# A change to a kernel

A Trainium2 kernel in Tile. Each change is traced through the code before it is run; then its result is given, and at the end why.

## The kernel

This version passes the check below. Parts that the changes do not touch are left out, as marked.

~~~python
import itertools
from contextlib import ExitStack
import concourse.bass as bass
import concourse.tile as tile
from concourse import mybir
from concourse.masks import make_identity
from concourse._compat import with_exitstack
F32 = mybir.dt.float32
BF16 = mybir.dt.bfloat16
FP8 = mybir.dt.float8e4
I32 = mybir.dt.int32
U8 = mybir.dt.uint8
# ... lines 13 to 15 left out
PSUM = bass.MemoryType.PSUM
P = 128
# ... lines 18 to 22 left out
def kernel_body(
# ... lines 24 to 38 left out
    e_bhh: bass.AP,
    n_wih: bass.AP,
    n_whh: bass.AP,
    n_bih: bass.AP,
    n_bhh: bass.AP,
    neigh_w: bass.AP,
    lin_w: bass.AP,
    out: bass.AP,
):
    nc = tc.nc
    N, F = x.shape
    NT = -(-N // P)
    FC = F // P
    HD = a1.shape[0] // 2
    H = F // HD
    K = gat_w.shape[0]
    GT = 4
    CB = 4
    W = GT * P
    CT = 32
# ... lines 59 to 70 stand in the diff
        return tc.tile_pool(name=name, bufs=bufs, reuse_waits="tile", **kw)
    const = ctx.enter_context(tc.tile_pool(name="const", bufs=1))
    xpool = ctx.enter_context(tc.tile_pool(name="xpool", bufs=1))
    small = ctx.enter_context(tc.tile_pool(name="small", bufs=4))
    dram = ctx.enter_context(tc.tile_pool(name="dram", bufs=1, space=bass.MemoryType.DRAM))
    ident = const.tile([P, P], F32, name="ident")
    make_identity(nc, ident)
    offdiag = const.tile([P, P], F32, name="offdiag")
    nc.vector.tensor_scalar(offdiag, ident, -1.0, 1.0, ALU.mult, ALU.add)
    offdiag_h = const.tile([P, P], BF16, name="offdiag_h")
    nc.vector.tensor_copy(offdiag_h, offdiag)
    neg_half = const.tile([P, 1], F32, name="neg_half")
    nc.gpsimd.memset(neg_half, -0.5)
# ... lines 84 to 98 stand in the diff
    st = xpool.tile([P, NT, 2, K], F32, name="st")
    e_col = xpool.tile([P, NT, K], F32, name="e_col")
    def moments(src, n):
        bst = small.tile([P, 6], F32, tag="bn_st", name="bn_st")
        nc.vector.bn_stats(bst[:n], src[:n])
        mv = small.tile([P, 2], F32, tag="bn_mv", name="bn_mv", bufs=12)
        nc.vector.bn_aggr(mv[:n], bst[:n])
        rstd = small.tile([P, 1], F32, tag="bn_rs", name="bn_rs", bufs=12)
        nc.vector.tensor_scalar(rstd[:n], mv[:n, 1:2], EPS, None, ALU.add)
        nc.gpsimd.tensor_tensor(rstd[:n], rstd[:n], neg_half[:n], ALU.pow)
        return mv[:n, 0:1], rstd[:n]
    def layernorm(dst, src, n):
        mean, rs = moments(src, n)
        nc.vector.tensor_scalar(dst[:n], src[:n], mean, rs, ALU.subtract, ALU.mult)
    def transposed(ps, pool, src, n, tag):
        pt = ps.tile([P, 4, P], F32, tag="tr", name="tr")
        for f in range(FC):
            nc.tensor.transpose(pt[:, f, :n], src[:n, f * P : (f + 1) * P], ident[:n, :n])
        dst = pool.tile([P, FC, P], F32, tag=tag, name=tag)
        nc.scalar.copy(dst[:, :, :n], pt[:, :FC, :n])
        return dst
    def rows_of_columns(ps, dst, col, n):
        m = dst.shape[1]
        pt = ps.tile([P, 4, P], F32, tag="tr", name="tr")
# ... lines 123 to 132 left out
    def load_block(pool, lo, hi, b, bufs):
        c0, c1 = blocks[b]
        s = pool if bufs is None else pool.tile([P, CB, W], F32, tag="blk", name="blk", bufs=bufs)
        for t in range(lo, hi):
            n, at = sz(t), (t - lo) * P
            nc.sync.dma_start(s[:, : c1 - c0, at : at + n], adj_t[t, :, c0:c1, :n])
            if c0 <= t < c1:
                d = s[:, t - c0, at : at + n]
                nc.gpsimd.tensor_tensor(d, d, offdiag[:, :n], ALU.mult)
        return s
# ... lines 143 to 145 left out
    def weights(pool, name, w, queue=nc.sync):
        wt = pool.tile([P, w.shape[0] // P, w.shape[1]], F32, name=name)
        queue.dma_start(wt, w.rearrange("(c p) j -> p c j", p=P))
        return wt
    def layer2_end(ps, pool, lwn, t, y):
        n = sz(t)
        xt = transposed(ps, pool, y, n, "xt")
        pz = ps.tile([P, 2 * F], F32, tag="pz", name="pz")
        for f in range(FC):
            nc.tensor.matmul(pz[:n], xt[:, f, :n], lwn[:, f, :], start=(f == 0), stop=(f == FC - 1))
        nc.scalar.copy(h3[t][:n], pz[:n, F:])
        nc.vector.tensor_tensor(y[:n], y[:n], pz[:n, :F], ALU.add)
        nc.gpsimd.dma_start(y3_d[t], y[:n])
    def gru_columns(pool, b, bih, bhh):
        raw = pool.tile([P, 2, 3 * FC], F32, tag="braw", name="braw", bufs=2)
        for i, src in enumerate((bih, bhh)):
            nc.scalar.dma_start(raw[:, i], src.rearrange("(c p) -> p c", p=P))
        nc.vector.tensor_tensor(raw[:, 0, : 2 * FC], raw[:, 0, : 2 * FC], raw[:, 1, : 2 * FC], ALU.add)
        nc.vector.tensor_scalar(
            b[:, 0:2].rearrange("p a c -> p (a c)"), raw[:, 0, : 2 * FC], 0.5, None, ALU.mult
# ... lines 166 to 180 stand in the diff
        w = width(lo, hi)
        acc = [ps_s.tile([P, W], F32, tag="s", name="s") for f in range(FC)]
        for bi, (c0, c1) in enumerate(blocks):
            s = load_block(*((eblk, lo, hi, bi, 4) if loads % 5 else (early, lo, hi, bi, None)))
            loads += 1
            for c2 in range(c0, c1, 2):
                for f in range(FC):
                    for c in range(c2, min(c2 + 2, c1)):
                        nc.tensor.matmul(
                            acc[f][:, :w], xs[c][:, f * P : (f + 1) * P], s[:, c - c0, :w],
                            start=(c == 0), stop=(c == NT - 1),
                        )
                yield c2
        supt = eblk.tile([P, FC, W], F32, tag="supt", name="supt", bufs=2)
        for f in range(FC):
            nc.scalar.copy(supt[:, f, :w], acc[f][:, :w])
        edges.append((g, supt))
    uw = const.tile([P, FC, K], F32, name="uw")
    lwn_d = dram.tile([P, FC, 2 * F], F32, name="lwn_d")
    def load_lwn(pool):
        lwn = pool.tile([P, FC, 2 * F], F32, name="lwn", bufs=1)
        nc.sync.dma_start(lwn, lwn_d)
        return lwn
    b_edge, b_node = (const.tile([P, 4, FC], F32, name=f"bcol{i}") for i in range(2))
    negative = const.tile([P, NT], F32, name="negative")
    nc.gpsimd.memset(negative, 0.0)
    TILES = P // CT
# ... lines 208 to 220 left out
    if True:
# ... lines 222 to 230 left out
        if True:
            def load_fall(dst, g, queue):
                at, w = spans[g][0] * P, width(*spans[g])
                off = at - spans[g - g % 2][0] * P
                queue.dma_start(dst[:, :, off : off + w], bcast_rows(fall_d, at, w))
            def layer1_projection(pool, t):
                n = sz(t)
                xt = transposed(ps_t, pool, xs[t], n, "xt")
# ... lines 239 to 251 left out
                pf = ps_t.tile([P, 4, P], F32, tag="tr", name="pf")
# ... lines 253 to 261 left out
            with pool("l0", 2) as l0:
# ... lines 263 to 280 left out
                with pool("prep", side="right") as prep:
                    a1_b = prep.tile([P, 2 * HD], F32, name="a1_b")
                    nc.scalar.dma_start(a1_b, bcast(a1, 2 * HD))
                    for f in range(FC):
                        for s in range(2):
                            tmp = prep.tile([P, H, HD], F32, tag="t1", name="t1")
# ... lines 287 to 292 left out
                            at = s * (H + F)
                            nc.vector.tensor_reduce(w1_a[:, f, at : at + H], tmp, AX.X, ALU.add)
                    for k in range(K):
                        wk = weights(prep, f"wk{k}", gat_w[k], nc.scalar)
# ... lines 297 to 305 left out
                    accs = [ps_acc.tile([P, 512], F32, tag="acc", name="acc") for _ in range(ahead)]
# ... lines 307 to 324 left out
                    acc = ps_acc.tile([P, 512], F32, tag="acc", name="acc")
# ... lines 326 to 333 left out
                    for o in range(FC):
                        pt = ps_t.tile([P, 4, P], F32, tag="tr", name="pt")
# ... lines 336 to 338 left out
                    for i in range(FC):
                        pt = ps_m.tile([P, 2 * F], F32, tag="pm", name="pt")
# ... lines 341 to 354 left out
                for t in range(ahead + 1, NT):
                    s = load_strip(l0, t)
                    last, acc = acc, ps_acc.tile([P, 512], F32, tag="acc", name="acc")
# ... lines 358 to 364 left out
            if True:
                banks = [range(g, min(g + TILES, len(spans))) for g in range(0, len(spans), TILES)]
# ... lines 367 to 373 left out
                def edge_part(t, m):
                    for b, w, acc in zip(banks, bw, pu):
                        for j, g in enumerate(b):
                            at = spans[g][0] * P
# ... lines 378 to 381 left out
                def edge_logits(pool, rows):
                    evs = rows.tile([P, len(banks), W], F32, tag="supt", name="evs", bufs=2)
                    for b, w, acc in zip(banks, bw, pu):
                        full = len(b) * CT
                        parts = pool.tile([P, W], F32, tag="parts", name="parts")
                        nc.scalar.copy(parts[:full, :w], acc[:full, :w])
                        pe = ps_t.tile([P, 4, P], F32, tag="tr", name="pe").rearrange("p i q -> p (i q)")
                        nc.tensor.matmul(
                            pe[: K * TILES, :w], add_parts[:full].rearrange("p k j -> p (k j)"), parts[:full, :w],
                            start=True, stop=True,
                        )
                        ev = evs[: K * TILES, b.start // TILES]
                        nc.scalar.copy(ev[:, :w], pe[: K * TILES, :w])
                        nc.vector.scalar_tensor_tensor(ev[:, :w], ev[:, :w], ALPHA, ev[:, :w], ALU.mult, ALU.max)
                        pc = ps_t.tile([P, 4, P], F32, tag="tr", name="pc")
                        for i in range(w // P):
                            nc.tensor.transpose(
                                pc[:, i, : K * TILES], ev[:, i * P : (i + 1) * P], ident[: K * TILES, : K * TILES]
# ... lines 400 to 406 stand in the diff
                            )
                def layer1_end(pool, t, s, sums, dens):
                    n = sz(t)
                    at = (t - [lo for lo, hi in spans if hi > t][0]) * P
                    pt = ps_t.tile([P, 4, P], F32, tag="tr", name="tr")
                    for q in range(H // 2):
                        nc.tensor.transpose(pt[:n, q, :], sums[q][s][:, at : at + n], ident)
                    nc.tensor.transpose(pt[:n, H // 2, :], dens[s][:, at : at + n], ident)
                    nc.gpsimd.tensor_tensor(xs[t][:n], xs[t][:n], beta_b[:n], ALU.add)
                    yield
                    rden = small.tile([P, H // 2, 2], F32, tag="rdenh", name="rdenh")
                    totals = pt[:n, H // 2, :].rearrange("p (q i c) -> p q i c", i=2, c=CT)[:, :, :, CT - 1]
                    if s == 0:
                        nc.vector.reciprocal(rden[:n], totals)
                    else:
                        for q in range(H // 2):
                            nc.vector.reciprocal(rden[:n, q], totals[:, q ^ s])
                    o = pool.tile([P, F], F32, tag="o", name="o", bufs=len(ended))
                    nc.vector.tensor_tensor(
                        o[:n].rearrange("p (h d) -> p h d", d=HD),
                        pt[:n, : H // 2, :].rearrange("p q (i d) -> p (q i) d", d=HD),
                        rden[:n].rearrange("p q i -> p (q i)")[:, :, None].to_broadcast([n, H, HD]),
                        ALU.mult,
                    )
                    mean, rs = moments(o, n)
                    nc.vector.scalar_tensor_tensor(o[:n], o[:n], mean, gamma_b[:n], ALU.subtract, ALU.mult)
                    yield
                    nc.vector.scalar_tensor_tensor(o[:n], o[:n], rs, xs[t][:n], ALU.mult, ALU.add)
                    mean, rs = moments(o, n)
                    yield
                    nc.vector.tensor_scalar(xs[t][:n], o[:n], mean, rs, ALU.subtract, ALU.mult)
                def mask_row(m, t):
                    nc.scalar.copy(m[:, :N], mask[:, t, :])
# ... lines 440 to 448 stand in the diff
                    nc.vector.tensor_tensor(own, own, offdiag_h[:n, :n], ALU.mult)
                    pm = ps_t.tile([P, 4, P], F32, tag="tr", name="pm")
                    for f in range(FC):
                        nc.tensor.matmul(
                            pm[:n, 0, :K], xt[:, f, :n], uw[:, f, :], start=(f == 0), stop=(f == FC - 1)
                        )
                    u = small.tile([P, K], F32, tag="u", name="u")
                    nc.scalar.copy(u[:n], pm[:n, 0, :K])
                    left = u[:n]
                    for i in range(3):
                        part = u_parts[:n, t, i * K : (i + 1) * K]
                        split.tensor_copy(part, left)
                        if i < 2:
                            r = small.tile([P, K], F32, tag="u_left", name="u_left")
                            split.tensor_tensor(r[:n], left, part, ALU.subtract)
                            left = r[:n]
                    for _ in range(gap):
                        yield
# ... lines 467 to 480 left out
                for g in range(0, len(spans), 2):
                    segs = spans[g : g + 2]
                    at, w = segs[0][0] * P, width(segs[0][0], segs[-1][1])
                    if g >= 4:
                        falls.append(fallp.tile([P, H, 2 * W], F32, tag="fall_b", name="fall_b"))
# ... lines 486 to 490 left out
                    def step(c):
# ... lines 492 to 498 left out
                        if q == 1 and c % 2 == 0 and c // 2 < len(halves):
                            t = ended[c // 2][0]
                            rows = two_rows[t % 2]
# ... lines 502 to 507 left out
                    for q in range(H // 2):
                        acc = [ps_acc.tile([P, W], F32, tag="acc", name="acc") for _ in segs]
                        den = ps_acc.tile([P, W], F32, tag="acc", name="den")
# ... lines 511 to 539 left out
                        got = []
# ... lines 541 to 549 left out
                def more(n):
# ... lines 551 to 568 left out
                ends = [layer1_end(tail, *a) for a in ended]
# ... lines 570 to 581 left out
            pt = ps_t.tile([P, 4, P], F32, tag="tr", name="pl")
# ... lines 583 to 587 left out
    def gru_t(ps, pool, dst, xt_in, ht, w, wih, whh, b):
        for j in range(FC):
            got = {}
            for i, nm in enumerate(("r", "z", "h", "n")):
                lo = min(i, 2) * F + j * P
                terms = []
                if nm != "n":
                    terms += [(whh[:, f, lo : lo + P], ht[:, f, :w]) for f in range(FC)]
                if nm != "h":
                    terms += [(wih[:, f, lo : lo + P], xt_in[:, f, :w]) for f in range(FC)]
                g = ps.tile([P, W], F32, tag="gate", name="gate")
                for q, (lt, rt) in enumerate(terms):
                    nc.tensor.matmul(g[:, :w], lt, rt, start=(q == 0), stop=(q == len(terms) - 1))
                if nm == "n":
                    got[nm] = g
                else:
                    s = pool.tile([P, W], F32, tag=f"g_{nm}", name=f"g_{nm}")
                    nc.scalar.activation(
                        s[:, :w], g[:, :w], AF.Identity if nm == "h" else AF.Tanh,
                        scale=0.5, bias=b[:, i, j : j + 1],
                    )
                    got[nm] = s
            r, z, h, n = got["r"][:, :w], got["z"][:, :w], got["h"][:, :w], got["n"][:, :w]
            nc.vector.scalar_tensor_tensor(r, r, 1.0, h, ALU.add, ALU.mult)
            nc.vector.tensor_tensor(r, r, n, ALU.add)
            nc.scalar.activation(r, r, AF.Tanh, bias=b[:, 3, j : j + 1])
            nc.vector.tensor_tensor(h, ht[:, j, :w], r, ALU.subtract)
            nc.vector.scalar_tensor_tensor(z, z, 1.0, h, ALU.add, ALU.mult)
            nc.vector.scalar_tensor_tensor(dst[:, j, :w], z, 0.5, r, ALU.mult, ALU.add)
    def store_stats(ps, pool, lo, hi):
        at, w = lo * P, width(lo, hi)
        pt = ps.tile([P, 4, P], F32, tag="tr", name="pst")
        for t in range(lo, hi):
            n = sz(t)
            nc.tensor.transpose(
                pt[: 2 * K, t - lo, :n], st[:n, t].rearrange("p i k -> p (i k)"), ident[:n, :n]
# ... lines 624 to 630 stand in the diff
        with (
            pool("e_rows", side="right") as rows,
            pool("ps_e", 1, space=PSUM) as ps_e,
            pool("ps_g", 4, space=PSUM) as ps_g,
        ):
            nc.vector.reciprocal(rdeg, rdeg)
# ... lines 637 to 663 stand in the diff
                nc.vector.scalar_tensor_tensor(
                    dtmp[:n, :n], blk, 1.0, ident[:n, :n], ALU.mult, ALU.mult, accum_out=diag[:n, t : t + 1]
                )
                nc.vector.tensor_tensor(blk, blk, offdiag[:n, :n], ALU.mult)
                none = rows.tile([P, N], BF16, tag="none", name="none", bufs=2)
                nc.vector.tensor_scalar(none[:n], a[:n], 0.0, NEG_INF, ALU.is_equal, ALU.mult)
                for k in range(K):
                    z = rows.tile([P, N], F32, tag="z", name="z", bufs=3)
                    nc.vector.tensor_tensor_reduce(
                        out=z[:n], in0=e_b[:n, k, :], in1=none[:n], scale=-1.0, scalar=HIGHEST,
                        op0=ALU.add, op1=ALU.min, accum_out=st[:n, t, 0, k : k + 1],
                    )
                    den = small.tile([P, 1], F32, tag="den", name="den")
                    nc.scalar.activation(
                        z[:n], z[:n], AF.Exp, scale=-1.0, bias=st[:n, t, 0, k : k + 1], accum_out=den[:n]
# ... lines 679 to 801 stand in the diff
                n = sz(t)
                s = load_strip(l3, t)
                o = l3.tile([P, F], F32, tag="o", name="o")
                nc.sync.dma_start(o[:n], y3_d[t])
                acc = ps_3.tile([P, 512], F32, tag="acc", name="acc")
                strip_matmul(acc[:n, :F], s, n, lambda c: h3[c])
                nc.vector.scalar_tensor_tensor(
                    o[:n], acc[:n, :F], rdeg[:n, t : t + 1], o[:n], ALU.mult, ALU.add
                )
                layernorm(o, o, n)
                nc.gpsimd.dma_start(out[t * P : t * P + n, :], o[:n])
    layer3()
    def layer2_signed():
        TG = 4
        groups = [range(g, min(g + TG, NT)) for g in range(0, NT, TG)]
        stack = ExitStack()
        work = stack.enter_context(tc.tile_pool(name="work", bufs=2))
        keep = stack.enter_context(tc.tile_pool(name="l2keep", bufs=1))
        gwork = stack.enter_context(tc.tile_pool(name="gwork", bufs=1))
        ps_acc = stack.enter_context(tc.tile_pool(name="ps_acc", bufs=2, space=PSUM))
        ps_t = stack.enter_context(tc.tile_pool(name="ps_t", bufs=1, space=PSUM))
        ps_m = stack.enter_context(tc.tile_pool(name="ps_m", bufs=1, space=PSUM))
        edge_d = [dram.tile([sz(t), F], F32, name=f"edge{t}") for t in range(NT)]
        def attend(acc, p, n, rhs, ptp):
            for g in groups:
                pt = ps_t.tile([P, TG, P], F32, tag="tr", name="tr")
                sb = ptp.tile([P, TG, P], F32, tag="pt", name="pt", bufs=2)
# ... lines 829 to 835 left out
        def gru(pool, xt_in, ht, h, n, w):
            wih, whh, bias = w
            rz = ps_m.tile([P, 2 * F], F32, tag="rz", name="rz")
            nh = ps_m.tile([P, 2 * F], F32, tag="nh", name="nh")
            terms = [(xt_in[:, f, :n], wih[:, f, :]) for f in range(FC)]
# ... lines 841 to 864 left out
        def gru_weights(pool, wih, whh, bih, bhh):
            got = [weights(pool, "wih", wih), weights(pool, "whh", whh)]
            bias = pool.tile([P, 4 * F], F32, name="bias")
# ... lines 868 to 875 left out
        e_b = keep.tile([P, 2 * K, N], F32, name="e_b")
        with tc.tile_pool(name="l2u", bufs=1) as l2u:
            uvw = l2u.tile([P, FC, 4 * K], F32, name="uvw")
            for k in range(K):
                wk = weights(l2u, f"wk{k}", gat_w[k])
# ... lines 881 to 889 left out
            for t in range(NT):
                n = sz(t)
                xt = transposed(ps_t, work, xs[t], n, "xt")
                pm = ps_m.tile([P, 2 * F], F32, tag="rz", name="pm")
# ... lines 894 to 898 left out
        with tc.tile_pool(name="l2a", bufs=1) as l2a:
            w_edge = gru_weights(l2a, e_wih, e_whh, e_bih, e_bhh)
            for t in range(NT):
# ... lines 902 to 904 left out
                acc = ps_acc.tile([P, 512], F32, tag="acc", name="acc")
# ... lines 906 to 926 left out
                xt = transposed(ps_t, work, xs[t], n, "xt")
                g = gru(gwork, supt, xt, xs[t], n, w_edge)
                nc.sync.dma_start(edge_d[t], g[:n])
        with tc.tile_pool(name="l2b", bufs=1) as l2b:
            lwn = load_lwn(l2b)
            w_node = gru_weights(l2b, n_wih, n_whh, n_bih, n_bhh)
            wk = l2b.tile([P, K, FC, F], F32, name="wk")
# ... lines 934 to 954 left out
                ykt = gwork.tile([P, K, FC, P], F32, tag="ykt", name="ykt")
# ... lines 956 to 966 left out
                    acc = ps_acc.tile([P, 512], F32, tag="acc", name="acc")
# ... lines 968 to 970 left out
                    pt = ps_t.tile([P, TG, P], F32, tag="tr", name="tr")
# ... lines 972 to 1007 left out
def kernel(**inputs):
# ... lines 1009 to 1023 left out
    for name in _INS:
        a = _np.ascontiguousarray(given[name].T if name in _TRANSPOSED else given[name])
        arrays[f"in_{name}_dram"] = a
        args.append(
            nc.dram_tensor(f"in_{name}_dram", a.shape, _mybir.dt.from_np(a.dtype), kind="ExternalInput").ap()
        )
    args.append(nc.dram_tensor("out_0_dram", (n, f), F32, kind="ExternalOutput").ap())
# ... lines 1031 to 1034 left out
~~~

## The check

Each version is built for the chip and then run in the instruction-level simulator with its race detector on. The run must end, and the outputs must be finite and agree with the reference within bounds. A version can fail by a data race, a semaphore race, a deadlock, NaN or inf, wrong values, a read of memory that it has not written, or a refusal by the build. The simulator fills memory that was never written with NaN and refuses most reads of bytes that still belong to an earlier tile. Tile gives a tile its slot at its first write; tiles of one tag take their slots in the order in which the code first writes them, while other ready work may be reordered; a deadlock over slots is found when the kernel is built.

## Change 1, to the kernel above

~~~diff
--- before.py
+++ after.py
@@ -59,12 +59,20 @@
     sizes = [NT // -(-NT // GT) + (i < NT % -(-NT // GT)) for i in range(-(-NT // GT))]
     spans = [(sum(sizes[:i]), sum(sizes[: i + 1])) for i in range(len(sizes))]
     blocks = [(c, min(c + CB, NT)) for c in range(0, NT, CB)]
+    NH, MH = N // 2, NT // 2
+    units = [(a, min(W, NH - a)) for a in range(0, NH, W)]
     def sz(i):
         return min(P, N - i * P)
     def width(lo, hi):
         return min(hi * P, N) - lo * P
     def bcast(row, n):
         return bass.AP(tensor=row.tensor, offset=row.offset, ap=[[0, P], [1, n]])
+    def pieces(lo, w):
+        while w:
+            t, a = divmod(lo, P)
+            b = min(P, a + w)
+            yield t, a, b
+            lo, w = lo + b - a, w - (b - a)
     def bcast_rows(d, lo, n):
         return bass.AP(tensor=d.tensor, offset=d.offset + lo, ap=[[0, P], [d.shape[1], d.shape[0]], [1, n]])
     def pool(name, bufs=1, **kw):
@@ -84,15 +92,20 @@
     xs = [xpool.tile([P, F], F32, name=f"x{t}") for t in range(NT)]
     nc.gpsimd.memset(xs[NT - 1], 0.0)
     turn = xpool.tile([P, NT * F], F32, name="turn")
-    x0 = h3 = [turn[:, t * F : (t + 1) * F] for t in range(NT)]
+    x0 = [turn[:, t * F : (t + 1) * F] for t in range(NT)]
+    ends_at = [max(u for u, (a, w) in enumerate(units) for h in range(2) for p in pieces(h * NH + a, w) if p[0] == t) for t in range(NT)]
+    by_end = sorted(range(NT), key=lambda t: ends_at[t])
+    h3 = [turn[:, by_end.index(t) * F : (by_end.index(t) + 1) * F] for t in range(NT)]
     nc.gpsimd.memset(x0[NT - 1], 0.0)
     row = turn[:, NT * F - N :]
     early = row[:, : CB * W].rearrange("p (c w) -> p c w", w=W)
     row2 = turn[:, :N]
     fall_d = dram.tile([H, N], F32, name="fall_d")
-    st_d = dram.tile([2 * K, N], F32, name="st_d")
+    st_d = [dram.tile([2 * K, 2, W], F32, name=f"st_{u}") for u in range(len(units))]
+    e_d = dram.tile([K, N], F32, name="e_d")
     y3_d = [dram.tile([sz(t), F], F32, name=f"y3_{t}") for t in range(NT)]
-    xt_d = [dram.tile([P, FC, W], F32, name=f"xt_{g}") for g in range(len(spans))]
+    xt_d = dram.tile([P, FC, N], F32, name="xt_d")
+    edge_d = dram.tile([P, FC, N], F32, name="edge_d")
     rdeg = xpool.tile([P, NT], F32, name="rdeg")
     nc.gpsimd.memset(rdeg, 1.0)
     diag = xpool.tile([P, NT], F32, name="diag")
@@ -166,15 +179,12 @@
         )
         nc.vector.tensor_scalar(b[:, 2], raw[:, 1, 2 * FC :], 0.5, None, ALU.mult)
         nc.vector.tensor_copy(b[:, 3], raw[:, 0, 2 * FC :])
-    def load_xt(pool, g):
-        w = width(*spans[g])
-        dst = pool.tile([P, FC, W], F32, tag="xt2", name="xt2")
-        nc.sync.dma_start(dst[:, :, :w], xt_d[g][:, :, :w])
+    def load_columns(pool, d, lo, w, tag, bufs=1):
+        dst = pool.tile([P, FC, W], F32, tag=tag, name=tag, bufs=bufs)
+        nc.sync.dma_start(dst[:, :, :w], d[:, :, lo : lo + w])
         return dst
-    edge_d = [dram.tile([P, FC, W], F32, name=f"edget{g}") for g in range(len(spans))]
     loads = 0
     edges = []
-    e_rows = {}
     def edge_sums(eblk, ps_s, g):
         nonlocal loads
         lo, hi = spans[g]
@@ -400,7 +410,8 @@
                             )
                         for j, g in enumerate(b):
                             lo, hi = spans[g]
-                            e_rows[g] = (ev, j)
+                            gw = width(lo, hi)
+                            nc.gpsimd.dma_start(e_d[:, lo * P : lo * P + gw], ev[j : K * TILES : TILES, :gw])
                             nc.vector.tensor_copy(
                                 e_col[:, lo:hi, :],
                                 pc[:, : hi - lo, : K * TILES].rearrange("p i (k j) -> p i k j", j=TILES)[:, :, :, j],
@@ -440,9 +451,7 @@
                 def layer1_logits(pool, t, m, fill, split, gap):
                     n = sz(t)
                     xt = transposed(ps_t, pool, xs[t], n, "xt")
-                    g = [hi > t for _, hi in spans].index(True)
-                    at = (t - spans[g][0]) * P
-                    nc.gpsimd.dma_start(xt_d[g][:, :, at : at + n], xt[:, :, :n])
+                    nc.gpsimd.dma_start(xt_d[:, :, t * P : t * P + n], xt[:, :, :n])
                     fill(m, t)
                     yield
                     own = m[:n, t * P : t * P + n]
@@ -624,7 +633,12 @@
             )
         sr = pool.tile([2 * K, W], F32, tag="sr", name="sr")
         nc.scalar.copy(sr[:, :w], pt.rearrange("p t n -> p (t n)")[: 2 * K, :w])
-        nc.gpsimd.dma_start(st_d[:, at : at + w], sr[:, :w])
+        for u, (a, uw) in enumerate(units):
+            for h in range(2):
+                c0, c1 = max(at, h * NH + a), min(at + w, h * NH + a + uw)
+                if c0 < c1:
+                    off = c0 - h * NH - a
+                    nc.gpsimd.dma_start(st_d[u][:, h, off : off + c1 - c0], sr[:, c0 - at : c1 - at])
     for s in (fall_stack, mask_stack, m_stack, ps_t_stack):
         s.close()
     with pool("e_work") as ework:
@@ -637,27 +651,19 @@
             wih, whh = weights(ework, "wih", e_wih), weights(ework, "whh", e_whh)
             e_b = rows.tile([P, K, N], F32, name="e_b")
             for k in range(K):
-                for g, (lo, hi) in enumerate(spans):
-                    at, w = lo * P, width(lo, hi)
-                    ev, j = e_rows[g]
-                    r = k * TILES + j
-                    pb = ps_g.tile([P, W], F32, tag="gate", name="pb")
-                    nc.tensor.matmul(
-                        pb[:, :w], ident[: K * TILES, r : r + 1].to_broadcast([K * TILES, P]), ev[:, :w],
-                        start=True, stop=True,
-                    )
-                    if k == 0 and g % 2:
-                        nc.vector.tensor_copy(e_b[:, k, at : at + w], pb[:, :w])
-                    else:
-                        nc.scalar.copy(e_b[:, k, at : at + w], pb[:, :w])
+                nc.scalar.dma_start(e_b[:, k], bcast(e_d[k], N))
             for _ in ahead:
                 pass
-            def row_stats(t):
+            order = sorted(range(NT), key=lambda t: (
+                min(u for u, (a, w) in enumerate(units) for h in range(2) for p in pieces(h * NH + a, w) if p[0] == t), t
+            ))
+            def row_stats(i):
+                t = order[i]
                 n = sz(t)
                 a = row2
-                if t % 2:
+                if i % 2:
                     a = rows.tile([P, N], F32, tag="arow", name="arow")
-                if t:
+                if i:
                     load_row(nc.gpsimd, a, t)
                 blk = a[:n, t * P : t * P + n]
                 dtmp = rows.tile([P, P], F32, tag="dtmp", name="dtmp")
@@ -679,123 +685,267 @@
                     )
                     nc.vector.reciprocal(st[:n, t, 1, k : k + 1], den[:n])
             def edge(g, supt, xt):
-                w = width(*spans[g])
+                at, w = spans[g][0] * P, width(*spans[g])
                 yt = ework.tile([P, FC, W], F32, tag="yt", name="yt")
                 gru_t(ps_g, ework, yt, supt, xt, w, wih, whh, b_edge)
-                nc.scalar.dma_start(edge_d[g][:, :, :w], yt[:, :, :w])
+                nc.scalar.dma_start(edge_d[:, :, at : at + w], yt[:, :, :w])
+            stored = 0
+            def store_rows(done):
+                nonlocal stored
+                while stored < done:
+                    n = 1
+                    while n < 4 and stored + n < done and order[stored + n] == order[stored] + n:
+                        n += 1
+                    store_stats(ps_e, rows, order[stored], order[stored] + n)
+                    stored += n
             for g, (lo, hi) in enumerate(spans):
-                for t in range(lo, hi):
-                    row_stats(t)
+                for i in range(lo, hi):
+                    row_stats(i)
                 last = g + 1 == len(spans)
                 if last:
-                    for i in range(g):
-                        store_stats(ps_e, rows, *spans[i])
-                    edges[-1] += (load_xt(ework, g),)
+                    store_rows(lo)
+                    edges[-1] += (load_columns(ework, xt_d, lo * P, width(lo, hi), "xt2", 2),)
                 else:
                     for c in edge_sums(eblk, ps_s, g + 1):
                         if c == CB * (CB - 1):
-                            edges[-1] += (load_xt(ework, g),)
+                            edges[-1] += (load_columns(ework, xt_d, lo * P, width(lo, hi), "xt2", 2),)
                 edge(*edges.pop(0))
-            store_stats(ps_e, rows, *spans[-1])
+            store_rows(NT)
     eblk_stack.close()
     with (
-        pool("n_first", side="right") as nfirst,
-        pool("n_work") as nwork,
-        pool("ps_a", 4, space=PSUM) as ps_a,
-        pool("ps_n", 1, space=PSUM) as ps_n,
-        pool("ps_g", 2, space=PSUM) as ps_g,
+        pool("n_right", side="right") as nright,
+        pool("n_left") as nleft,
+        ExitStack() as ps_stack,
     ):
-        def load_stats(lo, w):
-            st_b = nfirst.tile([P, 2 * K, W], F32, tag="st_b", name="st_b", bufs=2)
-            nc.sync.dma_start(st_b[:, :, :w], bcast_rows(st_d, lo * P, w))
-            return st_b
+        banks = ps_stack.enter_context(pool("ps_f", 1, space=PSUM, side="right"))
+        ps_a = ps_stack.enter_context(pool("ps_a", 1, space=PSUM))
+        node_w = lwn = None
+        loaded = 0
+        def bank():
+            return banks.tile([P, W], F32, tag="bank", name="bank")
+        def load_stats(u, k, i):
+            w = units[u][1]
+            dst = nleft.tile([P, 2, W], F32, tag=f"st{i}", name=f"st{i}", bufs=2 - i)
+            d = st_d[u][i * K + k]
+            src = bass.AP(tensor=d.tensor, offset=d.offset, ap=[[0, P], [W, 2], [1, w]])
+            nc.sync.dma_start(dst[:, :, :w], src)
+            return dst
+        def load_blocks(u, c):
+            nonlocal loaded
+            a, w = units[u]
+            if loaded % 3 == 2:
+                s = turn[:, NT * F - 4 * w :].rearrange("p (m h w) -> p m h w", m=2, h=2)
+            else:
+                s = nleft.tile([P, 2, 2, W], F32, tag="blk", name="blk", bufs=2)
+            loaded += 1
+            for h in range(2):
+                at = 0
+                for t, lo, hi in pieces(h * NH + a, w):
+                    nc.sync.dma_start(s[:, :, h, at : at + hi - lo], adj_t[t, :, c : NT : MH, lo:hi])
+                    if t % MH == c:
+                        d = s[:, t // MH, h, at : at + hi - lo]
+                        nc.gpsimd.tensor_tensor(d, d, offdiag[:, lo:hi], ALU.mult)
+                    at += hi - lo
+            return s
+        st_k = load_stats(0, 0, 0)
+        ts = []
+        def x_sums(c):
+            tt = nleft.tile([P, 4, P], F32, name=f"xq{c}")
+            b11, b12 = xs[c][:, :P], xs[c][:, P:]
+            b21, b22 = xs[c + MH][:, :P], xs[c + MH][:, P:]
+            nc.gpsimd.tensor_tensor(tt[:, 0], b12, b11, ALU.subtract)
+            nc.gpsimd.tensor_tensor(tt[:, 1], b22, tt[:, 0], ALU.subtract)
+            nc.gpsimd.tensor_tensor(tt[:, 2], b12, b22, ALU.subtract)
+            nc.gpsimd.tensor_tensor(tt[:, 3], b21, tt[:, 1], ALU.subtract)
+            ts.append(tt)
         def load_weights():
-            wih, whh = weights(nwork, "wih", n_wih), weights(nwork, "whh", n_whh)
+            wih, whh = weights(nleft, "wih", n_wih), weights(nleft, "whh", n_whh)
             nonlocal lwn
-            lwn = load_lwn(nwork)
-            wk = nwork.tile([P, K, FC, F], F32, name="wk")
+            lwn = load_lwn(nleft)
+            wk = nleft.tile([P, K, FC, F], F32, name="wk")
             for k in range(K):
                 nc.sync.dma_start(wk[:, k], gat_w[k].rearrange("(c p) j -> p c j", p=P))
             return wih, whh, wk
-        def node(g, ykt):
-            lo, hi = spans[g]
-            w = width(lo, hi)
-            wih, whh, wk = node_w
-            yt = nwork.tile([P, FC, W], F32, tag="yt", name="yt")
-            est = nwork.tile([P, FC, W], F32, tag="est", name="est")
-            et = nwork.tile([P, FC, W], F32, tag="et", name="et")
-            nc.sync.dma_start(et[:, :, :w], edge_d[g][:, :, :w])
+        def project(k, y, est, w):
+            for h in range(2):
+                for j in range(FC):
+                    pw = bank()
+                    for f in range(FC):
+                        nc.tensor.matmul(
+                            pw[:, :w], node_w[2][:, k, f, j * P : (j + 1) * P], y[:, f, h, :w],
+                            start=(f == 0), stop=(f == FC - 1),
+                        )
+                    e = est[h][:, j, :w]
+                    if k == 0:
+                        nc.scalar.mul(e, pw[:, :w], 1.0 / K)
+                    else:
+                        nc.vector.scalar_tensor_tensor(e, pw[:, :w], 1.0 / K, e, ALU.mult, ALU.add)
+                    yield
+        def cell(est, xt, yt, w):
+            wih, whh, _ = node_w
             for j in range(FC):
-                pw = ps_g.tile([P, W], F32, tag="gate", name="gate")
-                for i in range(K * FC):
-                    k, f = divmod(i, FC)
-                    nc.tensor.matmul(
-                        pw[:, :w], wk[:, k, f, j * P : (j + 1) * P], ykt[:, k, f, :w],
-                        start=(i == 0), stop=(i == K * FC - 1),
-                    )
-                nc.scalar.mul(est[:, j, :w], pw[:, :w], 1.0 / K)
-            xt = load_xt(nwork, g)
-            gru_t(ps_g, nwork, yt, est, xt, w, wih, whh, b_node)
-            nc.vector.tensor_tensor(yt[:, :, :w], yt[:, :, :w], et[:, :, :w], ALU.add)
-            return yt
-        def node_rows(t, at, yt):
+                got = {}
+                for i, nm in ((0, "r"), (2, "h"), (3, "n"), (1, "z")):
+                    lo = min(i, 2) * F + j * P
+                    terms = []
+                    if nm != "n":
+                        terms += [(whh[:, f, lo : lo + P], xt[:, f, :w]) for f in range(FC)]
+                    if nm != "h":
+                        terms += [(wih[:, f, lo : lo + P], est[:, f, :w]) for f in range(FC)]
+                    g = bank()
+                    for q, (lt, rt) in enumerate(terms):
+                        nc.tensor.matmul(g[:, :w], lt, rt, start=(q == 0), stop=(q == len(terms) - 1))
+                    if nm == "n":
+                        nc.scalar.activation(yt[:, j, :w], g[:, :w], AF.Identity, bias=b_node[:, 3, j : j + 1])
+                    else:
+                        s = nleft.tile([P, W], F32, tag=f"g_{nm}", name=f"g_{nm}")
+                        nc.scalar.activation(
+                            s[:, :w], g[:, :w], AF.Identity if nm == "h" else AF.Tanh,
+                            scale=0.5, bias=b_node[:, i, j : j + 1],
+                        )
+                        got[nm] = s
+                    yield
+                r, z, h, n = got["r"][:, :w], got["z"][:, :w], got["h"][:, :w], yt[:, j, :w]
+                nc.vector.scalar_tensor_tensor(r, r, 1.0, h, ALU.add, ALU.mult)
+                nc.vector.tensor_tensor(r, r, n, ALU.add)
+                nc.scalar.activation(r, r, AF.Tanh)
+                nc.vector.tensor_tensor(h, xt[:, j, :w], r, ALU.subtract)
+                nc.vector.scalar_tensor_tensor(z, z, 1.0, h, ALU.add, ALU.mult)
+                nc.vector.scalar_tensor_tensor(n, z, 0.5, r, ALU.mult, ALU.add)
+        shared = {}
+        def node_rows(t, src):
             n = sz(t)
-            pt = ps_n.tile([P, 4, P], F32, tag="tr", name="tr")
+            pt = bank()
             for f in range(FC):
-                nc.tensor.transpose(pt[:n, f, :], yt[:, f, at : at + n], ident)
-            y = nwork.tile([P, F], F32, tag="y", name="y", bufs=2)
+                nc.tensor.transpose(pt[:n, f * P : (f + 1) * P], src[:, f, :n], ident)
+            y = nleft.tile([P, F], F32, tag="y", name="y", bufs=3)
             nc.vector.scalar_tensor_tensor(
-                y[:n], pt[:n, :FC, :].rearrange("p f q -> p (f q)"), diag[:n, t : t + 1], xs[t][:n],
-                ALU.mult, ALU.add,
+                y[:n], pt[:n, :F], diag[:n, t : t + 1], xs[t][:n], ALU.mult, ALU.add,
             )
             layernorm(y, y, n)
             return t, y
-        def node_ends(last):
-            lo, hi = spans[last[0]]
-            yt = node(*last)
-            y = None
-            for t in range(lo, hi):
-                done, y = y, node_rows(t, (t - lo) * P, yt)
-                if done:
-                    layer2_end(ps_n, nwork, lwn, *done)
-                yield
-            layer2_end(ps_n, nwork, lwn, *y)
-        last = node_w = lwn = ends = None
-        for g, (lo, hi) in enumerate(spans):
-            w = width(lo, hi)
-            st_b = load_stats(lo, w)
-            blks = {}
+        def rows_turned(t, y):
+            n = sz(t)
+            pt = bank()
+            for f in range(FC):
+                nc.tensor.transpose(pt[:, f * P : f * P + n], y[:n, f * P : (f + 1) * P], ident[:n, :n])
+            xt = nleft.tile([P, FC, P], F32, tag="xt", name="xt", bufs=2)
+            nc.scalar.copy(xt[:, :, :n], pt.rearrange("p (f q) -> p f q", q=P)[:, :FC, :n])
+            return t, y, xt
+        def rows_end(t, y, xt):
+            n = sz(t)
+            pz = bank()
+            for f in range(FC):
+                nc.tensor.matmul(pz[:n], xt[:, f, :n], lwn[:, f, :], start=(f == 0), stop=(f == FC - 1))
+            nc.scalar.copy(h3[t][:n], pz[:n, F:])
+            nc.vector.tensor_tensor(y[:n], y[:n], pz[:n, :F], ALU.add)
+            nc.gpsimd.dma_start(y3_d[t], y[:n])
+        def node(u, est):
+            a, w = units[u]
+            nxt = None
+            for h in range(2):
+                lo = h * NH + a
+                xt, et = nxt or [load_columns(nleft, d, lo, w, tag) for d, tag in ((xt_d, "xt2"), (edge_d, "et"))]
+                yt = nleft.tile([P, FC, W], F32, tag="yt", name="yt")
+                yield from cell(est[h], xt, yt, w)
+                nc.vector.tensor_tensor(yt[:, :, :w], yt[:, :, :w], et[:, :, :w], ALU.add)
+                tiles, at = [], 0
+                for t, c0, c1 in pieces(lo, w):
+                    src = yt[:, :, at : at + c1 - c0]
+                    at += c1 - c0
+                    if c1 - c0 < sz(t):
+                        first = t not in shared
+                        if first:
+                            shared[t] = nleft.tile([P, FC, P], F32, name=f"yt{t}")
+                        nc.gpsimd.tensor_copy(shared[t][:, :, c0:c1], src)
+                        if first:
+                            continue
+                        src = shared[t]
+                    tiles.append((t, src))
+                got, turned = [], []
+                for i in range(len(tiles) + 2):
+                    if i < len(tiles):
+                        got.append(node_rows(*tiles[i]))
+                        yield
+                    if i >= 2:
+                        rows_end(*turned[i - 2])
+                        yield
+                    if 0 < i <= len(tiles):
+                        turned.append(rows_turned(*got[i - 1]))
+                        yield
+                    if i == 1 and h == 0:
+                        nxt = [load_columns(nleft, d, NH + a, w, tag) for d, tag in ((xt_d, "xt2"), (edge_d, "et"))]
+        urgent, later = [], []
+        def between():
+            for q in (urgent, later):
+                while q:
+                    if next(q[0], q) is not q:
+                        return
+                    q.pop(0)
+        for u, (_, w) in enumerate(units):
+            est = [nleft.tile([P, FC, W], F32, tag="est", name="est", bufs=3) for h in range(2)]
             for k in range(K):
-                acc = [ps_a.tile([P, W], F32, tag="acc", name="acc") for f in range(FC)]
-                for bi, (c0, c1) in enumerate(blocks):
-                    if k == 0:
-                        blks[bi] = load_block(nfirst, lo, hi, bi, 8)
-                    for c in range(c0, c1):
-                        p = nwork.tile([P, W], F32, tag="p", name="p", bufs=5)
-                        nc.vector.tensor_scalar(
-                            p[:, :w], st_b[:, k, :w], e_col[:, c, k : k + 1], 0.0, ALU.add, ALU.min
-                        )
-                        nc.scalar.activation(p[:, :w], p[:, :w], AF.Exp)
-                        nc.vector.tensor_tensor(p[:, :w], p[:, :w], blks[bi][:, c - c0, :w], ALU.mult)
-                        for f in range(FC):
-                            nc.tensor.matmul(
-                                acc[f][:, :w], xs[c][:, f * P : (f + 1) * P], p[:, :w],
-                                start=(c == 0), stop=(c == NT - 1),
-                            )
-                    if k == 1 and ends:
-                        next(ends, None)
-                if k == 0:
-                    if last:
-                        ends = node_ends(last)
-                        next(ends)
-                    else:
+                m1 = ps_a.tile([P, W], F32, tag="m1", name="m1")
+                m26, m75, m43 = (ps_a.tile([P, 2, W], F32, tag=nm, name=nm) for nm in ("m26", "m75", "m43"))
+                for c in range(MH):
+                    if u == 0 and k == 0:
+                        x_sums(c)
+                    blk = load_blocks(u, c)
+                    pa = []
+                    for i in range(2):
+                        p = nright.tile([P, 2, W], F32, tag=f"p{i}", name=f"p{i}", bufs=3)
+                        at = c + i * MH
+                        nc.scalar.activation(p[:, :, :w], st_k[:, :, :w], AF.Exp, bias=e_col[:, at, k : k + 1])
+                        nc.vector.scalar_tensor_tensor(p[:, :, :w], p[:, :, :w], 1.0, blk[:, i, :, :w], ALU.min, ALU.mult)
+                        pa += [p[:, 0, :w], p[:, 1, :w]]
+                    a11, a21, a12, a22 = pa
+                    s = nright.tile([P, 3, W], F32, tag="s", name="s", bufs=2)
+                    s1, s2, s4 = (s[:, i, :w] for i in range(3))
+                    nc.vector.tensor_tensor(s1, a21, a22, ALU.add)
+                    nc.vector.tensor_tensor(a21, a21, a11, ALU.subtract)
+                    nc.vector.tensor_tensor(s2, s1, a11, ALU.subtract)
+                    nc.vector.tensor_tensor(s4, a12, s2, ALU.subtract)
+                    tt = ts[c]
+                    for i, (dst, lt, rt) in enumerate((
+                        (m1, xs[c][:, :P], a11),
+                        (m26[:, 0], xs[c + MH][:, :P], a12),
+                        (m75[:, 0], tt[:, 2], a21),
+                        (m75[:, 1], tt[:, 0], s1),
+                        (m26[:, 1], tt[:, 1], s2),
+                        (m43[:, 0], tt[:, 3], a22),
+                        (m43[:, 1], xs[c + MH][:, P:], s4),
+                    )):
+                        nc.tensor.matmul(dst[:, :w], lt, rt, start=(c == 0), stop=(c == MH - 1))
+                        if i in (2, 5):
+                            between()
+                    if u == 0 and k == 0 and c == 2:
                         node_w = load_weights()
-                    ykt = nwork.tile([P, K, FC, W], F32, tag="ykt", name="ykt")
+                    if c == MH - 3:
+                        rz = load_stats(u, k, 1)
+                        more = (u, k + 1) if k + 1 < K else (u + 1, 0)
+                        if more[0] < len(units):
+                            st_k2 = load_stats(*more, 0)
+                st_k = st_k2
+                t1 = nleft.tile([P, W], F32, tag="m1s", name="m1s")
+                nc.scalar.copy(t1[:, :w], m1[:, :w])
+                y = nleft.tile([P, FC, 2, W], F32, tag="yk", name="yk")
+                yq = y.rearrange("p f h w -> p (f h) w")[:, :, :w]
+                nc.vector.tensor_tensor(
+                    yq[:, 0::3], t1[:, None, :w].to_broadcast([P, 2, w]), m26[:, :, :w], ALU.add
+                )
+                nc.vector.tensor_tensor(
+                    yq[:, 1:3], yq[:, 3:4].to_broadcast([P, 2, w]), m75[:, :, :w], ALU.add
+                )
+                nc.vector.tensor_tensor(yq[:, 3], yq[:, 1], m75[:, 1, :w], ALU.add)
+                nc.vector.tensor_tensor(yq[:, 1:3], yq[:, 1:3], m43[:, :, :w], ALU.add)
                 for f in range(FC):
-                    nc.vector.tensor_tensor(ykt[:, k, f, :w], acc[f][:, :w], st_b[:, K + k, :w], ALU.mult)
-            last = (g, ykt)
-        for _ in node_ends(last):
-            pass
+                    nc.vector.tensor_tensor(y[:, f, :, :w], y[:, f, :, :w], rz[:, :, :w], ALU.mult)
+                urgent.append(project(k, y, est, w))
+            later.append(node(u, est))
+        ps_stack.close()
+        banks = ps_stack.enter_context(pool("ps_end", 8, space=PSUM))
+        while urgent or later:
+            between()
     def layer3():
         with pool("l3", 2, side="right") as l3, pool("ps_3", 3, space=PSUM) as ps_3:
             for t in range(NT):
~~~

### Trace

1. Hunks in order.
   - `NH`, `MH`, `units`, `pieces`: new index helpers.
   - `h3` becomes a permuted view of `turn`. `st_d` becomes one DRAM tile per unit. `e_d` is new, and `xt_d` and `edge_d` become one DRAM tile each.
   - `load_columns` replaces `load_xt`; `e_rows` goes.
   - `edge_logits` stores rows of `ev` to `e_d`; `layer1_logits` stores to `xt_d`.
   - `store_stats` splits its columns by unit and half.
   - The edge phase loads `e_b` by DMA, visits rows by `order`, and stores through `store_rows`.
   - The node phase is rewritten: seven products into `m1`, `m26`, `m75`, `m43`; one rotating PSUM tile `bank`; generators run by `between()`; tags `st0`, `st1`, `blk`, `p0`, `p1`, `s`, `est`, `yk`, `y`, `xt`, `yt`, `xt2`, `et`.

2. Sizes. N is not printed. `early` needs N ≥ 2048, and `xs[c][:, P:]` used as a 128-wide operand needs F = 256. The slice `c : NT : MH` gives two chunks only for even NT. A trial N = 2708 gives NT = 22, MH = 11, NH = 1354, units (0,512), (512,512), (1024,330), spans 4,4,4,4,3,3. The rest uses these numbers with K = 2. An odd NT would break the slice, but nothing printed says NT is odd.

3. Is the product algebra right? `pa` is (i0,h0), (i0,h1), (i1,h0), (i1,h1), named a11, a21, a12, a22, which is the output-by-source view. `s1` = a21+a22 is formed before a21 is overwritten with a21-a11. `s2` = s1-a11 and `s4` = a12-s2. On the x side: tt0 = b12-b11, tt1 = b22-tt0, tt2 = b12-b22, tt3 = b21-tt1. So m75[0] is (-S3)(-T3) = P7, m75[1] = P5, m26 = P2, P6, and m43 = -P4, P3. Then yq0 = P1+P2 and yq3 = P1+P6; yq1 = yq3+P7 and yq2 = yq3+P5; yq3 = yq1+P5; yq1 += -P4 and yq2 += P3. With index f*2+h these are C11, C21, C12, C22. Correct.

4. PSUM. `m1` is one bank, and the three [P, 2, W] fp32 tiles are two banks each: 7, plus one `bank` makes 8. Each matmul output is at most 512 fp32 at a bank start, and the seven accumulation groups sit in seven banks, so no `start` clears another group's bits. Every combining VectorE op has one PSUM input, as the Trainium skill requires, because `t1` was copied out first. `ps_end` with 8 opens only after `ps_stack.close()`.

5. Does `exp` before `min` create NaN? Was: min(x, 0), then exp. Now: exp, then `ALU.min` with 1.0, then the mask. Even if exp overflows, min gives 1 before the multiply by a zero of `blk`, so no inf times 0 arises. Ordinary values agree. Padded partitions of the last chunk were already read through `e_col` and `blk` by the old loop, and `xs[NT - 1]` is zeroed there.

6. Mask and block indices. `adj_t[t, :, c : NT : MH, lo:hi]` is [P, 2, len], matching `s[:, :, h, at:...]`. The diagonal exists where t is c or c+11; `t % MH == c` and slot `t // MH` (0 or 1) pick it. Unit 0, h=1 starts at 1354: tile 10 columns 74:128, tiles 11 to 13, tile 14 columns 0:74. Unit 2, h=1 ends at tile 21 columns 0:20, which equals `sz(21)`.

7. Can `turn` blocks destroy `h3`? In units 0 and 1 the block takes the last 2048 of 5632 columns, from 3584. `h3` tiles ending in unit 0 (0-3, 11-13) take positions 0 to 6, columns below 1792. Tiles ending in unit 1 (4-7, 14-17) take positions 7 to 14, up to 3840, which overlaps 3584. But `node(1, ...)` is queued after unit 1's last block, and unit 2's blocks start at 5632-1320 = 4312. Positions 15 to 21 are written by node(2), after all blocks. Closed. Tile 21 keeps position 21, and its padding lanes hold only finite block data; `strip_matmul` itself is left out.

8. Can `est` (3 slots) deadlock? Unit 1's h=1 tile needs unit 0's h=0 slot, read by `cell` in node(0). `between()` runs 22 times per k. In unit 1, k=0: 4 steps go to `project`, 18 to node(0), whose first cell takes 8, so the reads are traced before k=1's `project` writes. Unit 2's h=1 tile needs unit 1's h=0. Node(0) has 8+12+8+9 = 37 steps; 36 fit in unit 1. Unit 2, k=0: 4 for `project`, about 1 for node(0), 17 left for node(1), whose first cell needs 8. Closed before the k=1 write.

9. Other slots. `yk` has one slot; its `project` needs 4 of 22 steps before the next write. `y` with 3: y(i), y(i-1), y(i-2) are live, and `rows_end` of i-2 is traced before y(i+1). `xt` with 2 suffices. `xt2` and `et` for h=1 load at i == 1, after the h=0 cell and addition. `st0` with 2 holds current and next; `st1` is read at the end of its k. `bank` is evacuated before every yield.

10. Shared tiles. Tile 10 gets columns 74:128 in unit 0 and 0:74 in unit 2; 14 and 18 are also split at column 74 between two units. `if first: continue` delays the read until both parts exist. `ends_at` uses the same rule.

11. DRAM contents. `e_d` rows come from `ev[j : K * TILES : TILES]`, partitions j and j+4, equal to the old `r = k * TILES + j`; only dim 0 steps partitions, as DMA needs. The spans cover N. `st_d` intersections: `off = c0 - h*NH - a` covers each unit's w columns, and `load_stats` reads only w of W. The inner `uw` is local to `store_stats`. `order` begins with 0, so the preloaded `row2` still matches i = 0; groups are consecutive and at most 4 long, fitting `pt`.

12. SBUF, node phase, bytes per partition. Right: 24576+12288 = 36864. Left: st 12288, blk 16384, xq 22528, GRU weights 12288, lwn and wk 8192, est 12288, g 6144, y and xt 5120, yt 4096, shared 3072, xt2 and et 8192, m1s and yk 10240; sum 120832. With xs and turn 45056: 202752. The limit is about 208 KiB, leaving about 10,000 for `const`, `small` and the small xpool tiles; the printed ones are a few KiB, with some lines left out. Edge phase: about 195120 including the extra 4096 of `xt2`, also below the limit.

13. Gate rewrite. `n` now gets bias 3 through Identity, and the later Tanh has no bias: the same sum. `yt[:, j]` holds n until the final write. `est` is scaled by 1.0/K at each k, matching the former total.

14. Weighing. No fault was found. The riskiest access is the block placed in `turn` beside the new `h3`; `by_end` with the 4*w tail closes it. Next are the `est` rotation, closed by the step count, and the SBUF margin, which left-out tiles could narrow. The forecast is that the version passes.

Verdict before the run: it passes the check (chance of passing: 77 in 100).

### Result

The version produced NaN or inf.

~~~text
NonfiniteError: dt.float32@st0_5877_set:[[1024, 128], [1, 1024]]_acted has 1497 nonfinite elements, 1.142120361328125%
~~~

## Trying a fix

The message says that an activation reading the `st0` tile, pattern 128 by 1024, gave 1497 nonfinite elements of 131072. That is the node phase's `nc.scalar.activation(p[:, :, :w], st_k[:, :, :w], AF.Exp, bias=...)`. A value from `st_k` is the negated maximum over a row's own neighbours, so adding a non-neighbour's `e_col` can give a large positive sum, and fp32 Exp then overflows. The count is no multiple of 128 or of 1024, so whole unwritten columns or partitions do not explain it. The old code capped the sum at 0 before Exp. The change moved the cap behind it, as `ALU.min` with 1.0, which repairs the product but not the inf already written. A repair can cap each pair's sum before Exp; capping `st_k` alone cannot bound it. `row_stats` needs nothing, since `none` adds `NEG_INF` to the non-neighbours before its Exp and its neighbours' exponents stay at or below zero.

~~~diff
--- before.py
+++ after.py
@@ -896,6 +896,9 @@
                         p = nright.tile([P, 2, W], F32, tag=f"p{i}", name=f"p{i}", bufs=3)
                         at = c + i * MH
-                        nc.scalar.activation(p[:, :, :w], st_k[:, :, :w], AF.Exp, bias=e_col[:, at, k : k + 1])
-                        nc.vector.scalar_tensor_tensor(p[:, :, :w], p[:, :, :w], 1.0, blk[:, i, :, :w], ALU.min, ALU.mult)
+                        nc.vector.tensor_scalar(
+                            p[:, :, :w], st_k[:, :, :w], e_col[:, at, k : k + 1], 0.0, ALU.add, ALU.min
+                        )
+                        nc.scalar.activation(p[:, :, :w], p[:, :, :w], AF.Exp)
+                        nc.vector.tensor_tensor(p[:, :, :w], p[:, :, :w], blk[:, i, :, :w], ALU.mult)
                         pa += [p[:, 0, :w], p[:, 1, :w]]
                     a11, a21, a12, a22 = pa
~~~

Exp now receives at most 0 and returns at most 1, with the same weights as before the change. No tile is added and the first writes of `p0` and `p1` keep their order, so slots and SBUF totals stay as built; VectorE gets one more instruction per chunk half. The remaining risk is a fault that the early stop hid: rounding in the seven-product form, the `h3` placement in `turn`, or the shared tiles. Those traced clean, so a pass is likely. Chance of passing: 86 in 100.

The patched version passed the check.

The run confirms that capping the sum before Exp clears the error and that the check finds no further fault behind it; the patched version was not run on a chip. It does not show which pairs overflowed. The patch cures the fault: it gives up the addition of `e_col` through the activation's `bias` and the `scalar_tensor_tensor` that fused the cap with the mask, and keeps the seven products, the units and the generators.

## Why change 1 failed

The rule comes from the check, which lists NaN or inf as a failure apart from wrong values, and from the message, which names an activation's own result: that result must be finite too, and not only the output. The Trainium skill's ScalarE page says that exp overflows far positive. Before the change, `0.0, ALU.add, ALU.min` protected these lines.

On a chip, by the code's arithmetic, min(inf, 1) is 1 and a finite `blk` follows, so the output would likely be unharmed.

The trace in hindsight. Step 5 went wrong. It says "Even if exp overflows, min gives 1 before the multiply by a zero of `blk`, so no inf times 0 arises". The arithmetic holds for the final value, but the step assumed that an inf on the way there is allowed. It conceded the overflow and closed on its later removal.

The printed code pointed there: the diff removes the cap that stood before `AF.Exp`, and nothing bounds `e_col` against the `st` of a row that is not its neighbour. How large the sums grow depends on inputs not printed, so the overflow was a strong risk rather than a certainty.

Step 14 then ranked the `turn` overlay, the `est` rotation and the SBUF margin, and left this one out. On the trial sizes the other counts recheck: 37 generator steps in node(0), 202752 bytes in the node phase, and `h3` columns up to 3840 against unit 2's blocks from 4312. The patched version keeps those parts.

To carry over. When a change moves a clamp from before an exponential to after it, bound the exponential's own argument over masked pairs too, since a checker that inspects an activation's own result objects to an inf that the next instruction would remove.
